# A change to a kernel

A Trainium2 kernel in raw Bass. Each change is traced through the code before it is run; then its result is given, and at the end why.

## The inputs

The reference program's inputs, by name, type and shape:

~~~text
x: float32 [64, 64, 256]
ctx_1024: float32 [64, 256, 256]
mask_Bx1x1xS2_bk0: bool [64, 1, 1, 256]
L0_xattn_Wq: float32 [256, 256]
L0_xattn_Wk: float32 [256, 256]
L0_xattn_Wv: float32 [256, 256]
L0_xattn_Wo: float32 [256, 256]
L0_xattn_rel_bias: float32 [16, 32]
L0_attn_norm_g: float32 [256]
L0_attn_norm_b: float32 [256]
L0_attn_Wq: float32 [256, 1024]
L0_attn_Wkv: float32 [256, 2048]
L0_attn_q_scale: float32 [64]
L0_attn_k_scale: float32 [64]
L0_attn_null_kv: float32 [16, 4, 64]
L0_attn_Wout: float32 [1024, 256]
L0_ffn_wi: float32 [1024, 256]
L0_ffn_bi: float32 [1024]
L0_ffn_wo: float32 [256, 1024]
L0_ffn_bo: float32 [256]
L0_ffn_lora_A: float32 [8, 16, 256]
L0_ffn_lora_B: float32 [8, 1024, 16]
L0_ffn_gate_w: float32 [8, 256]
L0_ffn_gate_b: float32 [8]
~~~

## The kernel

This version passes the check below. Parts that the changes do not touch are left out, as marked.

~~~python
from contextlib import ExitStack
import numpy as np
import concourse.bass as bass
from concourse import mybir
F32, F16 = mybir.dt.float32, mybir.dt.float16
I32, U8 = mybir.dt.int32, mybir.dt.uint8
ALU = mybir.AluOpType
ACT = mybir.ActivationFunctionType
AX = mybir.AxisListType.X
P = 128
B, TQ, TK, D = 64, 64, 256, 256
BU = P // TQ
UNITS = B // BU
KD = D // P
XH, XD = 16, D // 16
XPAIRS = XH // 2
XTILES = BU * XPAIRS
NBUCKET, DIAGS = 32, TQ + TK
AH, AD, NNULL = 16, 64, 2
# ... lines 20 to 31 left out
TURN_LAG = 3
PV_LAG = 2
QUAD = 4
S_BUFS, PT_BUFS = TURN_LAG + 1, 2 * QUAD
SLOTS = range(-14, 2 * (XTILES + TURN_LAG + PV_LAG))
SLOT = dict(
# ... lines 38 to 47 left out
    dve_x_residual=(-12,), dve_x_split_turned=(-14,), dve_a_residual=(-9,), dve_x_split_k=(-14, -14),
    dve_x_spread_q=(-13,), dve_f_stats=(-7,), dve_a_stats=(-11, -10), dve_f_norm=(-6,), dve_a_norm=(-11, -8),
    dve_f_split_turned=(-3,), dve_a_split_turned=(-8, 0), dve_a_lengths=(2, 4), dve_a_unit=(8, 10),
# ... lines 51 to 57 stand in the diff
PER_UNIT = dict(
    x_loaded=16, ctx_loaded=16, mask_loaded=16, out_stored=16,
# ... lines 60 to 67 stand in the diff
    aq_turned=2, aq_spread=2, ak_turned=2, ak_placed=2, as_done=4, as_biased=4, a_soft=10,
    a_exp=2, ap_turned=4, ap_copied=4, apv_done=2, apv_hi=2, apv_copied=2, ao_done=1, x2_ready=1,
    f_kept=1, f_stats=2, f_rstd=2, f_normed=1, f_turned=1, f_turned_copied=2, z_done=1,
# ... lines 71 to 73 left out
ONCE = ("consts", "rel_loaded", "first_consts", "table_stored", "table_loaded", "set_pe", "set_act", "set_dve", "set_pool",
        "half", "staged0", "staged1", "split_hi", "split_lo")
def constants():
    r = np.arange(DIAGS) - (TQ - 1)
    far = 8 + sum((np.abs(r) >= t).astype(np.int64) for t in (12, 16, 23, 32, 46, 64, 91))
    bucket = (r > 0) * 16 + np.where(np.abs(r) < 8, np.abs(r), far)
    onehot = (bucket[None, :] == np.arange(NBUCKET)[:, None]).astype(np.float32)
    start = 2.0 ** (-2.0 ** (-(np.log2(AH) - 3)))
    slopes = np.array([start * start ** i for i in range(AH)], dtype=np.float32)
    q = np.arange(TQ)[:, None]
    col = np.concatenate([NNULL + np.arange(TQ), np.arange(NNULL)])[None, :]
    dist = -np.abs(col - (q + NNULL)).astype(np.float32)
    alibi = slopes[None, :, None] * dist[:, None, :]
# ... lines 87 to 100 stand in the diff
            return ctx.enter_context(nc.sbuf_tensor(name, shape, dt))
        def bank(name):
            return ctx.enter_context(nc.psum_tensor(name, [P, 512], F32))
        sem = {n: ctx.enter_context(nc.semaphore(n)) for n in (*PER_UNIT, *ONCE)}
        def at(name, u, k):
            return u * PER_UNIT[name] + k
        def seen(u):
            return not isinstance(u, int) or u >= 0
# ... lines 109 to 119 left out
        f_wi, f_wo = split("f_wi", [P, KD, FF]), split("f_wo", [P, FC, D])
        f_loraB, f_zw = split("f_loraB", [P, FF]), split("f_zw", [P, KD, P + E])
        f_bi, f_bis = sb("f_bi", [BIAS_ROWS, 2 * P]), sb("f_bis", [BIAS_ROWS, 2 * P], F16)
# ... lines 123 to 129 stand in the diff
        reltab = sb("reltab", [XH, DIAGS])
        bias = sb("bias", [P, XPAIRS, TK])
        nulls = sb("nulls", [AH * NNULL, AD])
        null_sq = sb("null_sq", [AH * NNULL, AD])
        null_len, half = sb("null_len", [AH * NNULL, 2]), sb("half", [P, 2 * AH])
        x_ld, x_res, x_n = sb("x_ld", [P, D]), sb("x_res", [P, D]), sb("x_n", [P, D])
        ctxT, mask32, negm = sb("ctxT", [P, KD, BU, TK]), sb("mask32", [32, BU * TK // 4], I32), sb("negm", [32, BU * TK], F16)
        x_st, x_mv, x_rs = sb("x_st", [P, 6]), sb("x_mv", [P, 2]), sb("x_rs", [P, 2])
        ctxS, xnT = split("ctxS", [P, KD, BU * TK]), split("xnT", [P, KD, P])
        qT, kT = split("qT", [P, KD, BU, 2, TQ]), sb("kT", [P, KD, 2, BU, TK], F16)
        v = sb("v", [P, BU * 2, D])
# ... lines 141 to 149 stand in the diff
        a_st, a_mv, a_rs = sb("a_st", [P, 2, 6]), sb("a_mv", [P, 2, 2]), sb("a_rs", [P, 2, 2])
        aT = split("aT", [P, KD, P])
        a_nT, anT = sb("a_nT", [P, KD, P]), split("anT", [P, KD, P])
# ... lines 153 to 159 left out
        akT = sb("akT", [P, APAIRS, BU, AK])
        av = sb("av", [AK, BU, INNER])
# ... lines 162 to 175 left out
        ps_s = [bank("ps_s0"), bank("ps_s1")]
        ps_t = [bank("ps_t0"), bank("ps_t1")]
        ps_o = bank("ps_o")
# ... lines 179 to 187 left out
        def due(name, s):
            return [n for n, slot in enumerate(SLOT[name]) if slot == s]
# ... lines 190 to 210 left out
        def _(sp):
            def load(u):
                if seen(u - 1):
                    sp.wait_ge(sem["x_normed"], lone(sp, "x_normed", u - 1, 1))
                if seen(u - 1):
                    sp.wait_ge(sem["x_kept"], lone(sp, "x_kept", u - 1, 1))
                sp.dma_start(x_ld[:], io["x"][bass.ts(u, P), :]).then_inc(sem["x_loaded"], 16)
                if seen(u - 1):
                    sp.wait_ge(sem["mask_scaled"], lone(sp, "mask_scaled", u - 1, 1))
                sp.dma_start(mask32[:], io["mask"][bass.ts(u, 1), :].broadcast_to([32, BU * TK // 4])).then_inc(sem["mask_loaded"], 16)
            def load_ctx(u):
                if seen(u - 1):
                    sp.wait_ge(sem["ctx_split"], lone(sp, "ctx_split", u - 1, 2))
                if seen(u - 1):
                    sp.wait_ge(sem["v_done"], lone(sp, "v_done", u - 1, 2))
                sp.dma_start(ctxT[:].rearrange("p c b k -> p (c b k)"),
                             io["ctxT"][bass.ts(u, P), :]).then_inc(sem["ctx_loaded"], 16)
            def stack_mask(u):
                sp.wait_ge(sem["mask_scaled"], lone(sp, "mask_scaled", u, 1))
                if seen(u - 1):
                    sp.wait_ge(sem["scores_done"], lone(sp, "scores_done", u - 1, XTILES))
                sp.dma_start(kst[MASK_ROW:P].rearrange("p n b k -> p n (b k)"),
                             negm[:].unsqueeze(1).broadcast_to([32, XPAIRS, BU * TK])).then_inc(sem["mask_stacked"], 16)
            def get(to, hbm, first, name):
                rows = to.shape[0]
# ... lines 236 to 238 left out
            def stack_k_out(u):
                if seen(u - 1):
                    sp.wait_ge(sem["k_stacked"], lone(sp, "k_stacked", u - 1, 32))
                sp.wait_ge(sem["k_copied"], lone(sp, "k_copied", u, 2))
                sp.dma_start(k_hbm.ap().rearrange("g k p n -> p (g k) n"),
                             kT[:].rearrange("p g k b n -> p (g k) (b n)")).then_inc(sem["k_out"], 16)
            def stack_q_out(u):
                if seen(u - 1):
                    sp.wait_ge(sem["q_stacked"], lone(sp, "q_stacked", u - 1, 32))
                for k, done in enumerate(("q_hi", "q_spread")):
                    sp.wait_ge(sem[done], lone(sp, done, u, 1))
                    sp.dma_start(q_hbm.ap()[:, k].rearrange("g p n -> p g n"),
                                 qT[:, k].rearrange("p g b h q -> p g (b h q)")).then_inc(sem["q_out"], 16)
            def stack_k_in(u):
                if seen(u - 1):
                    sp.wait_ge(sem["scores_done"], lone(sp, "scores_done", u - 1, XTILES))
                sp.wait_ge(sem["k_out"], lone(sp, "k_out", u, 16))
                get(kst[0:32], k_hbm, 0, "k_stacked")
                get(kst[32:96], k_hbm, 0, "k_stacked")
            def stack_q_in(u):
                if seen(u - 1):
                    sp.wait_ge(sem["scores_done"], lone(sp, "scores_done", u - 1, XTILES))
                sp.wait_ge(sem["q_out"], lone(sp, "q_out", u, 32))
                get(qst[0:64], q_hbm, 0, "q_stacked")
                get(qst[64:96], q_hbm, 0, "q_stacked")
            def const(dst, src):
                sp.dma_start(dst, src).then_inc(sem["consts"], 16)
                const.n += 1
            const.n = 0
            def piece(n):
                if n >= 2:
                    sp.wait_ge(sem["split_lo"], n - 1)
                name, first, cols, _ = pieces[n]
                src = io[name][:, first:first + cols].rearrange("(c p) n -> p c n", p=P)
                to = staged(n)[0].rearrange("p (c n) -> p c n", n=cols)
                sp.dma_start(to, src).then_inc(sem["staged1" if n % 2 else "staged0"], 16)
            sp.dma_start(relT[:], io["relT"]).then_inc(sem["rel_loaded"], 16)
            sp.dma_start(onehot[:], io["c_onehot"]).then_inc(sem["rel_loaded"], 16)
            load(0)
            load_ctx(0)
# ... lines 279 to 285 stand in the diff
            for n in range(2, X_PIECES):
                piece(n)
            sp.wait_ge(sem["table_stored"], 16)
            for h2 in range(2):
                src = bass.AP(table_ap.tensor, h2 * TQ * DIAGS + TQ - 1,
                              [[DIAGS - 1, TQ], [2 * TQ * DIAGS, XPAIRS], [1, TK]])
                sp.dma_start(bias[h2 * TQ:(h2 + 1) * TQ, :, :], src).then_inc(sem["table_loaded"], 16)
            const(nulls[:], io["null_k"])
            const(av[TQ:AK, 0, :], io["null_v"])
            const(av[TQ:AK, 1, :], io["null_v"])
            sp.wait_ge(sem["half"], 2)
            const(f_bi[0:4, :], io["f_bi"])
            const(f_bi[32:BIAS_ROWS, :], io["f_bi"])
            const(f_chunk[:], io["c_chunk"])
            const(f_bo2[:], io["f_bo"].partition_broadcast(P))
            const(f_gb[:], io["f_gb"].partition_broadcast(P))
            const(lower[:], io["c_lower"])
            const(a_g[:], io["a_g"])
            const(a_b[:], io["a_b"])
            for h2 in range(2):
                const(a_qs[h2 * AD:(h2 + 1) * AD, :], io["a_qs"])
                const(a_ks[h2 * AD:(h2 + 1) * AD, :], io["a_ks"])
            const(alibi[:], io["c_alibi"])
            assert const.n == N_CONST
            def step(i, do_x, do_a, do_f):
                if do_x:
# ... lines 312 to 323 left out
                if do_f:
                    u = i - 2
                    sp.wait_ge(sem["out_ready"], lone(sp, "out_ready", u, 1))
                    sp.dma_start(out[bass.ts(u, P), :], f_out[:]).then_inc(sem["out_stored"], 16)
            steps(sp, step)
            sp.wait_ge(sem["out_stored"], 16 * UNITS)
        ALL_CONST = 16 * N_CONST
        @block.tensor
        def _(pe):
            mm, turn = nc.tensor.matmul, nc.tensor.transpose
            def mm3(to, left, right, start, stop, **flags):
                mm(to, left(0), right(0), start=start, stop=False, **flags)
                mm(to, left(0), right(1), start=False, stop=False, **flags)
                return mm(to, left(1), right(0), start=False, stop=stop, **flags)
            def setup_table():
                pe.wait_ge(sem["rel_loaded"], 32)
                mm(ps_s[0][0:XH, 0:DIAGS], relT[:], onehot[:], start=True, stop=True)\
                    .then_inc(sem["set_pe"], 1)
                pe.wait_ge(sem["set_dve"], 1)
            def setup_nulls():
                pe.wait_ge(sem["consts"], ALL_CONST)
                pe.wait_ge(sem["set_pool"], 3)
                turn(ps_a[0][0:AD, 0:AH * NNULL], nulls[:], ident[0:32, 0:32])\
                    .then_inc(sem["set_pe"], 1)
                pe.wait_ge(sem["set_act"], 1)
            def x_k(u, g):
                if isinstance(u, int) and u == 0:
# ... lines 351 to 358 stand in the diff
                last.then_inc(sem["k_done"], 1)
            def x_v(u, n):
                if isinstance(u, int) and u == 0:
                    pe.wait_ge(sem["split_lo"], 2)
                if seen(u - 1):
                    pe.wait_ge(sem["probs_copied"], at("probs_copied", u - 1, XTILES - 1 + n))
# ... lines 365 to 371 left out
            def x_turn(u):
# ... lines 373 to 375 left out
                for c in range(KD):
                    last = turn(ps_f[:, c * P:(c + 1) * P], x_n[:, c * P:(c + 1) * P], ident[:])
# ... lines 378 to 388 left out
            def x_scores(u, t):
# ... lines 390 to 395 left out
                elif t >= 2:
                    pe.wait_ge(sem["biased"], at("biased", u, t - 1))
# ... lines 398 to 404 stand in the diff
                    pe.wait_ge(sem["probs_copied"], at("probs_copied", u, t - 1))
                for c in range(2):
                    last = turn(ps_t[t % 2][:, c * P:(c + 1) * P], S[:, t % S_BUFS, c * P:(c + 1) * P], ident[:])
                last.then_inc(sem["probs_turned"], 1)
            def x_pv(u, n):
                b, g = n // KD, n % KD
                pe.wait_ge(sem["probs_copied"], at("probs_copied", u, QUAD * (n + 1)))
# ... lines 412 to 415 left out
                o = ps_o[:, (g * BU + b) * P:(g * BU + b + 1) * P]
                for c in range(2):
                    for p4 in range(QUAD):
                        pair = QUAD * g + p4
# ... lines 420 to 425 stand in the diff
                    last = mm3(ps_o[:, 0:D], lambda k: oT[:, k, g].rearrange("p b q -> p (b q)"),
                               lambda k: wo[:, k, g, :], g == 0, g == KD - 1)
                last.then_inc(sem["xo_done"], 1)
            def a_turn(u, n):
# ... lines 430 to 436 left out
                for c in range(KD):
                    last = turn(ps_a[0][:, (n * KD + c) * P:(n * KD + c + 1) * P],
                                src[:, c * P:(c + 1) * P], ident[:])
# ... lines 440 to 563 left out
            pe.wait_ge(sem["first_consts"], 32)
            pe.wait_ge(sem["half"], 4)
            def step(i, do_x, do_a, do_f):
# ... lines 567 to 571 left out
                for s in SLOTS:
# ... lines 573 to 614 left out
                    if do_f:
                        for n in due("pe_f_first", s):
                            f_first(uf, n)
                        for n in due("pe_f_second", s):
                            f_second(uf, n)
# ... lines 620 to 625 stand in the diff
                        if s % 2 == 1 and 0 <= t - TURN_LAG < XTILES:
                            x_turn_probs(i, t - TURN_LAG)
                        if s % 2 == 1 and 0 <= t - TURN_LAG - PV_LAG and (t - TURN_LAG - PV_LAG) % QUAD == QUAD - 1:
                            x_pv(i, (t - TURN_LAG - PV_LAG) // QUAD)
            steps(pe, step)
        @block.scalar
        def _(act):
            go = nc.scalar.activation
            def setup_nulls():
# ... lines 635 to 637 left out
                for h2 in range(2):
                    for b in range(BU):
                        last = go(akT[h2 * AD:(h2 + 1) * AD, :, b, TQ:AK], src[:, h2], ACT.Copy)
                last.then_inc(sem["set_act"], 1)
            def split_hi(n):
                act.wait_ge(sem["staged1" if n % 2 else "staged0"], 16 * (n // 2 + 1))
                src, hi, _ = staged(n)
                go(hi, src, ACT.Copy, scale=UP).then_inc(sem["split_hi"], 1)
            def x_split_ctx(u):
# ... lines 647 to 649 left out
                go(ctxS[:, 0].rearrange("p c n -> p (c n)"), ctxT[:].rearrange("p c b k -> p (c b k)"),
                   ACT.Copy).then_inc(sem["ctx_split"], 1)
            def x_copy_turned(u):
                act.wait_ge(sem["x_turned"], at("x_turned", u, 1))
                go(xnT[:, 0].rearrange("p c t -> p (c t)"), ps_f[:, 0:2 * P], ACT.Copy)\
                    .then_inc(sem["x_turned_copied"], 1)
            def x_copy_k(u, g):
# ... lines 657 to 660 left out
                go(kT[:, g, 0].rearrange("p b k -> p (b k)"), ps_s[g][:], ACT.Copy, scale=DOWN)\
                    .then_inc(sem["k_hi"], 1)
            def x_spread_q(u):
# ... lines 664 to 666 left out
                q = ps_f[:, 256:512].rearrange("p (n q) -> p n q", q=TQ)
                for h2 in range(2):
                    rows = slice(h2 * 64, h2 * 64 + 64)
                    last = go(qT[rows, 0, :, :, h2].rearrange("p g b q -> p (g b) q"), q[rows], ACT.Copy, scale=DOWN)
# ... lines 671 to 676 stand in the diff
                act.wait_ge(sem["probs_turned"], at("probs_turned", u, t + 1))
                if t % QUAD == 0:
                    n = t // QUAD
                    if n >= 2:
                        act.wait_ge(sem["pv_done"], at("pv_done", u, n - 1))
                    elif seen(u - 1):
                        act.wait_ge(sem["pv_done"], at("pv_done", u - 1, XTILES // QUAD - 1 + n))
                go(pT[:, t % PT_BUFS].rearrange("p c m -> p (c m)"), ps_t[t % 2][:, 0:2 * P], ACT.Copy)\
                    .then_inc(sem["probs_copied"], 1)
            def x_copy_v(u, n):
                if n == 0:
                    if seen(u - 1):
                        act.wait_ge(sem["pv_done"], at("pv_done", u - 1, XTILES // QUAD))
# ... lines 690 to 704 stand in the diff
                   ACT.Copy).then_inc(sem["merged"], 1)
            def a_copy_turned(u, n):
                act.wait_ge(sem["a_turned"], at("a_turned", u, n + 1))
                if n == 0:
                    if seen(u - 1):
                        act.wait_ge(sem["av_done"], at("av_done", u - 1, 2))
                    go(aT[:, 0].rearrange("p c t -> p (c t)"), ps_a[0][:, 0:2 * P], ACT.Copy)\
                        .then_inc(sem["ax_split"], 1)
                else:
                    if seen(u - 1):
                        act.wait_ge(sem["aq_done"], at("aq_done", u - 1, 2))
                    for c in range(KD):
                        last = go(a_nT[:, c, :], ps_a[0][:, (2 + c) * P:(3 + c) * P], ACT.Identity,
                                  bias=a_b[:, c:c + 1], scale=a_g[:, c:c + 1])
                    last.then_inc(sem["a_turned_copied"], 1)
                    act.wait_ge(sem["a_turned_copied"], at("a_turned_copied", u, 1))
                    go(anT[:, 0].rearrange("p c t -> p (c t)"), a_nT[:].rearrange("p c t -> p (c t)"), ACT.Copy)\
                        .then_inc(sem["an_split"], 1)
            def a_copy_raw(u, which, n):
# ... lines 724 to 728 left out
                go(a_raw[:, which, 8 * n:8 * n + 8, :].rearrange("p h d -> p (h d)"),
                   ps_a[1 - n][:], ACT.Copy, scale=DOWN).then_inc(sem[copied], 1)
                if seen(u - 1) and n == 0:
                    act.wait_ge(sem["a_sumsq"], at("a_sumsq", u - 1, which + 1))
                go(a_sq[:, which, 8 * n:8 * n + 8, :].rearrange("p h d -> p (h d)"),
                   ps_a[1 - n][:], ACT.Square, scale=DOWN).then_inc(sem["a_squared"], 1)
            def a_copy_v(u, n):
# ... lines 736 to 739 left out
                for b in range(BU):
                    go(av[0:TQ, b, n * 512:(n + 1) * 512], ps_a[1 - n][b * TQ:(b + 1) * TQ, :],
                       ACT.Copy, scale=DOWN).then_inc(sem["av_copied"], 1)
            def a_exp(u, half):
                act.wait_ge(sem["a_soft"], at("a_soft", u, 2 * half + 2))
                s = aS[:, 8 * half:8 * half + 8, :].rearrange("p h k -> p (h k)")
                go(s, s, ACT.Exp).then_inc(sem["a_exp"], 1)
            def a_copy_probs(u, n):
# ... lines 748 to 751 left out
                go(apT[:, 4 * n:4 * n + 4, :].rearrange("k h t -> k (h t)"), ps_a[(n + 1) % 2][0:AK, :],
                   ACT.Copy).then_inc(sem["ap_copied"], 1)
# ... lines 754 to 788 left out
            def a_spread(u, n):
# ... lines 790 to 793 left out
                for h2 in range(2):
                    rows = slice(h2 * AD, (h2 + 1) * AD)
# ... lines 796 to 798 left out
            def step(i, do_x, do_a, do_f):
# ... lines 800 to 805 left out
                for s in SLOTS:
# ... lines 807 to 849 left out
                    if do_x:
                        t = s // 2
                        if s % 2 == 0 and 0 <= t < XTILES:
# ... lines 853 to 865 stand in the diff
        def _(dve):
            tt, ts, stt = nc.vector.tensor_tensor, nc.vector.tensor_scalar, nc.vector.scalar_tensor_tensor
            def setup_table():
                dve.wait_ge(sem["set_pe"], 1)
                nc.vector.tensor_copy(reltab[:], ps_s[0][0:XH, 0:DIAGS]).then_inc(sem["set_dve"], 1)
            def setup():
                dve.wait_ge(sem["consts"], ALL_CONST)
                tt(a_qk[:], a_qs[:], a_ks[:], ALU.mult).then_inc(sem["set_dve"], 1)
                dve.wait_ge(sem["set_dve"], 2)
                ts(a_qk[:], a_qk[:], 8.0, None, ALU.mult).then_inc(sem["set_dve"], 1)
                dve.wait_ge(sem["set_pool"], 1)
                nc.vector.tensor_reduce(null_len[:, 0:1], null_sq[:], AX, ALU.add)\
                    .then_inc(sem["set_dve"], 1)
                ts(f_bo2[:], f_bo2[:], 2.0, None, ALU.mult).then_inc(sem["set_dve"], 1)
                ts(f_bis[:], f_bi[:], UP, None, ALU.mult).then_inc(sem["set_dve"], 1)
                dve.wait_ge(sem["set_dve"], 6)
                stt(f_bis[32:BIAS_ROWS, :], f_bi[32:BIAS_ROWS, :], UP, f_bis[32:BIAS_ROWS, :], ALU.mult, ALU.subtract)\
                    .then_inc(sem["set_dve"], 1)
            def split_lo(n):
                dve.wait_ge(sem["split_hi"], n + 1)
                src, hi, lo = staged(n)
                stt(lo, src, UP, hi, ALU.mult, ALU.subtract).then_inc(sem["split_lo"], 1)
# ... lines 888 to 891 left out
            def norm(src, dst, mv, rs):
                return ts(dst, src, mv[:, 0:1], rs[:, 1:2], ALU.subtract, ALU.mult)
# ... lines 894 to 901 left out
            def rest(to, of, less):
                return tt(to, of, less, ALU.subtract)
            def x_split_turned(u):
                dve.wait_ge(sem["x_turned_copied"], at("x_turned_copied", u, 1))
                flat = [xnT[:, k].rearrange("p c t -> p (c t)") for k in range(2)]
                rest(flat[1], ps_f[:, 0:2 * P], flat[0]).then_inc(sem["x_turned_copied"], 1)
            def x_spread_q(u):
                dve.wait_ge(sem["q_hi"], at("q_hi", u, 1))
                q = ps_f[:, 256:512].rearrange("p (n q) -> p n q", q=TQ)
                for h2 in range(2):
                    rows = slice(h2 * 64, h2 * 64 + 64)
                    hi, lo = (qT[rows, k, :, :, h2].rearrange("p g b q -> p (g b) q") for k in range(2))
                    last = stt(lo, q[rows], DOWN, hi, ALU.mult, ALU.subtract)
                last.then_inc(sem["q_spread"], 1)
            def x_split_k(u, g):
                dve.wait_ge(sem["k_hi"], at("k_hi", u, g + 1))
                hi, lo = (kT[:, g, k].rearrange("p b k -> p (b k)") for k in range(2))
                stt(lo, ps_s[g][:], DOWN, hi, ALU.mult, ALU.subtract).then_inc(sem["k_copied"], 1)
            def x_bias(u, t):
                b, pair = t // XPAIRS, t % XPAIRS
                dve.wait_ge(sem["scores_done"], lone(dve, "scores_done", u, t + 1))
                if t >= S_BUFS:
                    dve.wait_ge(sem["probs_turned"], lone(dve, "probs_turned", u, t - S_BUFS + 1))
                elif seen(u - 1):
                    dve.wait_ge(sem["probs_turned"], lone(dve, "probs_turned", u - 1, last_user(t, S_BUFS) + 1))
                nc.vector.tensor_tensor_reduce(
# ... lines 928 to 945 stand in the diff
                dve.wait_ge(sem["xo_done"], at("xo_done", u, 1))
                dve.wait_ge(sem["x_kept"], at("x_kept", u, 1))
                if seen(u - 1):
                    dve.wait_ge(sem["a_kept"], at("a_kept", u - 1, 1))
                if seen(u - 1):
                    dve.wait_ge(sem["a_normed"], at("a_normed", u - 1, 1))
                stt(x1[:], ps_o[:, 0:D], DOWN, x_res[:], ALU.mult, ALU.add).then_inc(sem["x1_ready"], 1)
# ... lines 953 to 965 left out
            def a_split_turned(u, n):
                if n == 0:
                    dve.wait_ge(sem["ax_split"], at("ax_split", u, 1))
                    rest(aT[:, 1].rearrange("p c t -> p (c t)"), ps_a[0][:, 0:2 * P],
                         aT[:, 0].rearrange("p c t -> p (c t)")).then_inc(sem["ax_split"], 1)
                else:
                    dve.wait_ge(sem["an_split"], at("an_split", u, 1))
                    rest(anT[:, 1], a_nT[:], anT[:, 0]).then_inc(sem["an_split"], 1)
# ... lines 974 to 982 left out
            def a_place_keys(u, n):
# ... lines 984 to 987 left out
                nc.vector.tensor_copy(
                    akT[:, 4 * n:4 * n + 4, :, 0:TQ],
                    ps_a[1 - n][:].rearrange("p (j b t) -> p j b t", j=4, b=BU)).then_inc(sem["ak_placed"], 1)
            def a_bias(u, n):
# ... lines 992 to 995 left out
                tt(aS[:, 4 * n:4 * n + 4, :], ps_a[(n + 1) % 2][:, 0:4 * AK].rearrange("p (h k) -> p h k", h=4),
                   alibi[:, 4 * n:4 * n + 4, :], ALU.add).then_inc(sem["as_biased"], 1)
# ... lines 998 to 1004 left out
            def a_softmax_end(u, part):
                h = slice(8 * part, 8 * part + 8)
                dve.wait_ge(sem["a_exp"], at("a_exp", u, part + 1))
                nc.vector.tensor_reduce(a_sum[:, h], aS[:, h, :], AX, ALU.add).then_inc(sem["a_soft"], 1)
                dve.wait_ge(sem["a_soft"], at("a_soft", u, 4 + 3 * part + 1))
                nc.vector.reciprocal(a_sum[:, h], a_sum[:, h]).then_inc(sem["a_soft"], 1)
# ... lines 1011 to 1013 left out
            def a_split_pv(u, n):
                dve.wait_ge(sem["apv_hi"], at("apv_hi", u, n + 1))
                hi, lo = (aoT[:, k, 4 * n:4 * n + 4, :].rearrange("p c t -> p (c t)") for k in range(2))
                rest(lo, ps_a[1 - n][:], hi).then_inc(sem["apv_copied"], 1)
            def a_residual(u):
# ... lines 1019 to 1024 left out
                stt(x2[:], ps_a[1][:, 0:D], DOWN, a_res[:], ALU.mult, ALU.add).then_inc(sem["x2_ready"], 1)
# ... lines 1026 to 1033 left out
            def f_split_turned(u):
                dve.wait_ge(sem["f_turned_copied"], at("f_turned_copied", u, 1))
                flat = [fT[:, k].rearrange("p c t -> p (c t)") for k in range(2)]
                rest(flat[1], ps_f[:, 0:2 * P], flat[0]).then_inc(sem["f_turned_copied"], 1)
            def f_split_z(u):
                dve.wait_ge(sem["z_turned_copied"], at("z_turned_copied", u, 1))
                flat = [zT[:, k].rearrange("p n t -> p (n t)") for k in range(2)]
                rest(flat[1], ps_f[:, 0:2 * P], flat[0]).then_inc(sem["z_turned_copied"], 1)
            def f_logits(u):
# ... lines 1043 to 1045 left out
                ts(z[:, 0:P], ps_f[:, 0:P], DOWN, None, ALU.mult).then_inc(sem["z_copied"], 1)
                stt(g_s[:], ps_f[:, P:P + E], DOWN, f_gb[:], ALU.mult, ALU.add).then_inc(sem["route"], 1)
# ... lines 1048 to 1050 left out
            def f_route(u):
                dve.wait_ge(sem["f_exp"], at("f_exp", u, 1))
                nc.vector.reciprocal(g_1[:, 2:3], g_1[:, 1:2]).then_inc(sem["route"], 1)
                dve.wait_ge(sem["route"], at("route", u, 3))
                ts(g_s[:], g_e[:], g_1[:, 2:3], None, ALU.mult).then_inc(sem["route"], 1)
# ... lines 1056 to 1059 left out
                tt(g_eq[:], other, mine, ALU.is_equal).then_inc(sem["route"], 1)
                dve.wait_ge(sem["route"], at("route", u, 5))
                tt(g_eq[:], g_eq[:], lower[:], ALU.mult).then_inc(sem["route"], 1)
                dve.wait_ge(sem["route"], at("route", u, 6))
                tt(g_gt[:], g_gt[:], g_eq[:], ALU.add).then_inc(sem["route"], 1)
                dve.wait_ge(sem["route"], at("route", u, 7))
                nc.vector.tensor_reduce(g_rank[:], g_gt[:], AX, ALU.add).then_inc(sem["route"], 1)
# ... lines 1067 to 1077 left out
                for n in range(2):
                    tt(zr[:, n], zs, g_sel[:, n, :].unsqueeze(2).broadcast_to([P, E, R]), ALU.mult)\
                        .then_inc(sem["z_routed"], 1)
                dve.wait_ge(sem["z_routed"], at("z_routed", u, 2))
                tt(zr[:, 2], zr[:, 1], zr[:, 0], ALU.subtract).then_inc(sem["z_routed"], 1)
            def f_second(u, n):
                dve.wait_ge(sem["hid_second"], at("hid_second", u, n + 1))
                h = f_h[:, 4 * n:4 * n + 4, :].rearrange("p c t -> p (c t)")
                stt(h, ps_f[:], 0.0, h, ALU.max, ALU.add).then_inc(sem["hid_ready"], 1)
            def f_split_hid(u, n):
                dve.wait_ge(sem["hid_hi"], at("hid_hi", u, n + 1))
                c = slice(4 * n, 4 * n + 4)
                stt(hT[:, 1, c, :], f_h[:, c, :], DOWN, hT[:, 0, c, :], ALU.mult, ALU.subtract)\
                    .then_inc(sem["hid_split"], 1)
            def f_final(u):
# ... lines 1093 to 1095 left out
                stt(f_out[:], ps_f[:, 0:D], DOWN, f_bo2[:], ALU.mult, ALU.add).then_inc(sem["y_sum"], 1)
                dve.wait_ge(sem["y_sum"], at("y_sum", u, 1))
                dve.wait_ge(sem["f_kept"], at("f_kept", u, 1))
                stt(f_out[:], f_out[:], g_1[:, 3:4], f_res[:], ALU.mult, ALU.add)\
                    .then_inc(sem["out_ready"], 1)
            setup_table()
            x_stats(0)
            split_lo(0)
# ... lines 1104 to 1111 stand in the diff
                for s in SLOTS:
                    if do_a:
                        for n in due("dve_x_residual", s):
                            x_residual(ua)
                    if do_x:
# ... lines 1117 to 1171 left out
                    if ahead:
                        for n in due("dve_x_stats", s):
                            x_stats(i + 1)
                        for n in due("dve_x_norm", s):
                            x_norm(i + 1)
                    if do_x:
# ... lines 1178 to 1185 stand in the diff
                    x_merge(i)
            steps(dve, step)
        @block.gpsimd
        def _(pool):
            tt, ts = nc.gpsimd.tensor_tensor, nc.gpsimd.tensor_scalar
            def setup():
                pool.memset(half[:], -0.5).then_inc(sem["half"], 1)
                pool.memset(f_bi[:], 0.0).then_inc(sem["half"], 1)
                pool.wait_ge(sem["half"], 2)
                pool.memset(qst[MASK_ROW:P], KEEP).then_inc(sem["half"], 1)
# ... lines 1196 to 1210 stand in the diff
                ts(rs[:, 0:1], mv[:, 1:2], EPS, None, ALU.add).then_inc(sem[done], 1)
                pool.wait_ge(sem[done], lone(pool, done, u, 2 * k + 1))
                tt(rs[:, 1:2], rs[:, 0:1], half[:, 0:1], ALU.pow).then_inc(sem[done], 1)
# ... lines 1214 to 1217 left out
            def x_split_ctx(u):
                pool.wait_ge(sem["ctx_split"], lone(pool, "ctx_split", u, 1))
                tt(ctxS[:, 1].rearrange("p c n -> p (c n)"), ctxT[:].rearrange("p c b k -> p (c b k)"),
# ... lines 1221 to 1226 left out
            def x_mask(u):
# ... lines 1228 to 1230 left out
                ts(negm[:], mask32[:].bitcast(U8), KEEP, -KEEP, ALU.mult, ALU.add).then_inc(sem["mask_scaled"], 1)
# ... lines 1232 to 1240 left out
            def a_length(u, which):
# ... lines 1242 to 1245 left out
                ts(ln, ln, 1e-24, None, ALU.max).then_inc(sem["a_len"], 1)
                pool.wait_ge(sem["a_len"], lone(pool, "a_len", u, 2 * which + 1))
                tt(ln, ln, half[:, 0:AH], ALU.pow).then_inc(sem["a_len"], 1)
# ... lines 1249 to 1294 left out
def kernel(**inputs):
# ... lines 1296 to 1321 left out
    io = {k: nc.dram_tensor("in_" + k, val.shape, mybir.dt.from_np(val.dtype), kind="ExternalInput").ap()
# ... lines 1323 to 1327 left out
~~~

## The check

Each version is built for the chip and then run in the instruction-level simulator with its race detector on. The run must end, and the outputs must be finite and agree with the reference within bounds. A version can fail by a data race, a semaphore race, a deadlock, NaN or inf, wrong values, a read of memory that it has not written, or a refusal by the build. The simulator fills memory that was never written with NaN and refuses most reads of bytes that still belong to an earlier tile.

## Change 1, to the kernel above

~~~diff
--- before.py
+++ after.py
@@ -51,7 +51,8 @@
     dve_a_place_keys=(10, 12), dve_a_bias=(17, 17, 18, 20), dve_a_softmax_top=(17, 21),
     dve_a_softmax_end=(21, 21), dve_a_split_pv=(38, 41), dve_f_logits=(2,), dve_f_route=(3,),
     dve_f_split_z=(6,), dve_f_second=(15, 21), dve_f_split_hid=(27, 36), dve_f_final=(41,), dve_x_stats=(31,),
-    dve_x_norm=(33,),
+    dve_x_norm=(33,), dve_x_inv=(33,), pe_x_turn_inv=(34,), act_x_copy_inv=(35,), pe_x_spread_inv=(37,),
+    act_x_copy_weights=(38,),
     pool_f_rstd=(6,), pool_a_rstd=(-1, 0), pool_a_length=(22, 29), pool_x_keep=(-5,), pool_a_keep=(16,),
     pool_f_keep=(1,), pool_x_rstd=(35,), pool_x_mask=(16,), pool_x_split_ctx=(40,),
 )
@@ -60,8 +61,8 @@
     x_stats=2, x_rstd=2, x_normed=1, x_kept=1, x_turned=1, x_turned_copied=2, ctx_split=2, q_done=1,
     q_hi=1, q_spread=1, k_done=2, k_hi=2, k_copied=2, v_done=2, v_copied=2, mask_scaled=1, mask_stacked=16,
     k_out=16, q_out=32, k_stacked=32, q_stacked=32,
-    scores_done=XTILES, biased=XTILES, exp_done=XTILES, recip_done=XTILES, probs_ready=XTILES,
-    probs_turned=XTILES, probs_copied=XTILES, pv_done=XTILES // QUAD, merge_a=1, merge_b=2, merged=2, xo_done=1,
+    scores_done=XTILES, biased=XTILES, exp_done=XTILES, inv_ready=1, inv_turned=1, inv_copied=1, weights_done=1, weights_copied=1,
+    probs_turned=XTILES, probs_copied=XTILES, pv_done=XTILES // QUAD, weighted=1, summed=1, merged=2, xo_done=1,
     x1_ready=1,
     a_kept=1, a_stats=4, a_rstd=4, a_normed=2, a_turned=2, a_turned_copied=1, ax_split=2, an_split=2, aq_done=2, ak_done=2,
     av_done=2, aq_copied=2, ak_copied=2, av_copied=4, a_squared=4, a_sumsq=2, a_len=4, a_unit=2,
@@ -87,14 +88,14 @@
     alibi = np.where((col > q + NNULL)[:, None, :], np.float32(-MASKED), alibi)
     alibi = np.tile(alibi, (BU, 1, 1)).astype(np.float32)
     row = np.arange(P)
-    parity = (row[:, None] // XD % 2 == np.arange(2)[None, :]).astype(np.float32)
+    pick = ((row[:, None, None] % 32 == row // 32) & (row // XD % 2 == np.arange(2)[:, None])).astype(np.float32)
     lower = np.tile((np.arange(E)[None, :] < np.arange(E)[:, None]).astype(np.float32)[None],
                     (P, 1, 1))
     chunk = np.zeros((BIAS_ROWS, 4, P), dtype=np.float16)
     for j in range(4):
         chunk[[j, 32 + j], j, :] = 1
     return dict(c_chunk=chunk, c_ident=np.eye(P, dtype=np.float32), c_onehot=onehot, c_alibi=alibi,
-                c_parity=parity, c_lower=lower)
+                c_pick=pick, c_lower=lower)
 def build(nc, io, out):
     with ExitStack() as ctx:
         def sb(name, shape, dt=F32):
@@ -123,7 +124,7 @@
         f_chunk = sb("f_chunk", [BIAS_ROWS, 4, P], F16)
         f_bo2, f_gb = sb("f_bo2", [P, D]), sb("f_gb", [P, E])
         ident, alibi = sb("ident", [P, P]), sb("alibi", [P, AH, AK])
-        parity = sb("parity", [P, 2])
+        pick = sb("pick", [P, 2, P])
         lower = sb("lower", [P, E, E])
         a_g, a_b, a_qs, a_ks = sb("a_g", [P, KD]), sb("a_b", [P, KD]), sb("a_qs", [P, 1]), sb("a_ks", [P, 1])
         relT, onehot = sb("relT", [NBUCKET, XH]), sb("onehot", [NBUCKET, DIAGS])
@@ -141,9 +142,10 @@
         qst = sb("qst", [P, XPAIRS, BU, 2 * TQ], F16)
         kst = sb("kst", [P, XPAIRS, BU, TK], F16)
         S = sb("S", [P, S_BUFS, TK])
-        x_nmx, x_sum, x_inv = sb("x_nmx", [P, XTILES]), sb("x_sum", [P, XTILES]), sb("x_inv", [P, XTILES])
+        x_nmx, x_sum, x_inv = sb("x_nmx", [P, XTILES]), sb("x_sum", [P, XTILES]), sb("x_inv", [P, P])
+        x_invT, weights = sb("x_invT", [P, P]), sb("weights", [P, 2 * BU * 2 * TQ])
         pT = sb("pT", [P, PT_BUFS, 2, P])
-        o_half, o_sum = sb("o_half", [P, KD, BU, TQ]), sb("o_sum", [P, KD, BU, TQ])
+        o_all, o_sum = sb("o_all", [P, KD, BU, 2, TQ]), sb("o_sum", [P, KD, BU, TQ])
         oT = split("oT", [P, KD, BU, TQ])
         x1 = sb("x1", [P, D])
         a_res, a_x, a_n = sb("a_res", [P, D]), sb("a_x", [P, D]), sb("a_n", [P, D])
@@ -279,7 +281,7 @@
             piece(0)
             piece(1)
             sp.dma_start(ident[:], io["c_ident"]).then_inc(sem["first_consts"], 16)
-            sp.dma_start(parity[:], io["c_parity"]).then_inc(sem["first_consts"], 16)
+            sp.dma_start(pick[:], io["c_pick"]).then_inc(sem["first_consts"], 16)
             sp.wait_ge(sem["set_dve"], 1)
             sp.dma_start(table_ap, reltab[:].unsqueeze(1).broadcast_to([XH, TQ, DIAGS]))\
                 .then_inc(sem["table_stored"], 16)
@@ -351,8 +353,10 @@
                     pe.wait_ge(sem["split_lo"], 1)
                 if g == 0:
                     pe.wait_ge(sem["ctx_split"], at("ctx_split", u, 2))
-                if seen(u - 1):
-                    pe.wait_ge(sem["biased"], at("biased", u - 1, XTILES - 1 + g))
+                if seen(u - 1) and g == 0:
+                    pe.wait_ge(sem["biased"], at("biased", u - 1, XTILES - 1))
+                if seen(u - 1) and g == 1:
+                    pe.wait_ge(sem["weights_copied"], at("weights_copied", u - 1, 1))
                 for c in range(KD):
                     last = mm3(ps_s[g][:], lambda k: wk[:, k, c, g * P:(g + 1) * P],
                                lambda k: ctxS[:, k, c, :], c == 0, c == KD - 1)
@@ -398,7 +402,7 @@
                 mm(ps_s[t % 2][:, 0:TK], qst[:, pair, b, :], kst[:, pair, b, :], start=True, stop=True)\
                     .then_inc(sem["scores_done"], 1)
             def x_turn_probs(u, t):
-                pe.wait_ge(sem["probs_ready"], at("probs_ready", u, t + 1))
+                pe.wait_ge(sem["exp_done"], at("exp_done", u, t + 1))
                 if t < 2:
                     pe.wait_ge(sem["v_copied"], at("v_copied", u, t + 1))
                 else:
@@ -420,6 +424,20 @@
                         last = mm(o[32 * p4:32 * p4 + 32, :], v[:, 2 * b + c, pair * 32:(pair + 1) * 32],
                                   pT[:, (QUAD * n + p4) % PT_BUFS, c, :], start=(c == 0), stop=(c == 1))
                 last.then_inc(sem["pv_done"], 1)
+            def x_turn_inv(u):
+                pe.wait_ge(sem["inv_ready"], at("inv_ready", u, 1))
+                pe.wait_ge(sem["biased"], at("biased", u, XTILES))
+                turn(ps_s[1][:, 0:P], x_inv[:], ident[:]).then_inc(sem["inv_turned"], 1)
+            def x_spread_inv(u):
+                pe.wait_ge(sem["inv_copied"], at("inv_copied", u, 1))
+                for h2 in range(2):
+                    for b in range(BU):
+                        for g in range(KD):
+                            n = ((g * BU + b) * 2 + h2) * TQ
+                            rows = slice(32 * (b * KD + g), 32 * (b * KD + g) + 32)
+                            last = mm(ps_s[1][:, n:n + TQ], pick[rows, h2, :],
+                                      x_invT[rows, h2 * TQ:(h2 + 1) * TQ], start=True, stop=True)
+                last.then_inc(sem["weights_done"], 1)
             def x_out(u):
                 pe.wait_ge(sem["merged"], at("merged", u, 2))
                 for g in range(KD):
@@ -620,6 +638,11 @@
                         for n in due("pe_f_y", s):
                             f_y(uf)
                     if do_x:
+                        for n in due("pe_x_turn_inv", s):
+                            x_turn_inv(i)
+                        for n in due("pe_x_spread_inv", s):
+                            x_spread_inv(i)
+                    if do_x:
                         t = s // 2
                         if s % 2 == 0 and 0 <= t < XTILES:
                             x_scores(i, t)
@@ -671,6 +694,9 @@
                 last.then_inc(sem["q_hi"], 1)
             def x_exp(u, t):
                 act.wait_ge(sem["biased"], at("biased", u, t + 1))
+                if t == 0:
+                    if seen(u - 1):
+                        act.wait_ge(sem["inv_ready"], at("inv_ready", u - 1, 1))
                 go(S[:, t % S_BUFS, :], S[:, t % S_BUFS, :], ACT.Exp, bias=x_nmx[:, t:t + 1], scale=-1.0,
                    accum_out=x_sum[:, t:t + 1]).then_inc(sem["exp_done"], 1)
             def x_copy_probs(u, t):
@@ -690,15 +716,16 @@
                 act.wait_ge(sem["v_done"], at("v_done", u, n + 1))
                 go(v[:, 2 * n:2 * n + 2, :].rearrange("p t d -> p (t d)"), ps_t[n][:], ACT.Copy,
                    scale=DOWN).then_inc(sem["v_copied"], 1)
+            def x_copy_inv(u):
+                act.wait_ge(sem["inv_turned"], at("inv_turned", u, 1))
+                go(x_invT[:], ps_s[1][:, 0:P], ACT.Copy).then_inc(sem["inv_copied"], 1)
+            def x_copy_weights(u):
+                act.wait_ge(sem["weights_done"], at("weights_done", u, 1))
+                if seen(u - 1):
+                    act.wait_ge(sem["weighted"], at("weighted", u - 1, 1))
+                go(weights[:], ps_s[1][:], ACT.Copy).then_inc(sem["weights_copied"], 1)
             def x_merge(u):
-                act.wait_ge(sem["pv_done"], at("pv_done", u, XTILES // QUAD))
-                if seen(u - 1):
-                    act.wait_ge(sem["merge_b"], at("merge_b", u - 1, 2))
-                o = ps_o[:].rearrange("p (g b h q) -> p g b h q", g=KD, b=BU, h=2)
-                go(o_half[:].rearrange("p g b q -> p (g b) q"),
-                   o.rearrange("p g b h q -> p (g b) h q")[:, :, 0, :],
-                   ACT.Copy, scale=parity[:, 0:1]).then_inc(sem["merge_a"], 1)
-                act.wait_ge(sem["merge_b"], at("merge_b", u, 2))
+                act.wait_ge(sem["summed"], at("summed", u, 1))
                 if seen(u - 1):
                     act.wait_ge(sem["xo_done"], at("xo_done", u - 1, 1))
                 go(oT[:, 0].rearrange("p g b q -> p (g b q)"), o_sum[:].rearrange("p g b q -> p (g b q)"),
@@ -853,13 +880,16 @@
                             x_exp(i, t)
                         if s % 2 == 1 and 0 <= t - TURN_LAG < XTILES:
                             x_copy_probs(i, t - TURN_LAG)
+                        for n in due("act_x_copy_inv", s):
+                            x_copy_inv(i)
+                        for n in due("act_x_copy_weights", s):
+                            x_copy_weights(i)
                 if do_x:
                     x_merge(i)
             split_hi(0)
             x_split_ctx(0)
             for n in range(1, X_PIECES):
                 split_hi(n)
-            act.wait_ge(sem["first_consts"], 32)
             act.wait_ge(sem["half"], 4)
             steps(act, step)
         @block.vector
@@ -928,18 +958,20 @@
                     out=S[:, t % S_BUFS, :], in0=ps_s[t % 2][:, 0:TK], in1=bias[:, pair, :], scale=-1.0,
                     scalar=BIG, op0=ALU.add, op1=ALU.min, accum_out=x_nmx[:, t:t + 1])\
                     .then_inc(sem["biased"], 1)
-            def x_scale(u, t):
-                dve.wait_ge(sem["exp_done"], at("exp_done", u, t + 1))
-                nc.vector.reciprocal(x_inv[:, t:t + 1], x_sum[:, t:t + 1]).then_inc(sem["recip_done"], 1)
-                dve.wait_ge(sem["recip_done"], at("recip_done", u, t + 1))
-                ts(S[:, t % S_BUFS, :], S[:, t % S_BUFS, :], x_inv[:, t:t + 1], None, ALU.mult)\
-                    .then_inc(sem["probs_ready"], 1)
+            def x_invert(u):
+                dve.wait_ge(sem["exp_done"], at("exp_done", u, XTILES))
+                if seen(u - 1):
+                    dve.wait_ge(sem["inv_turned"], at("inv_turned", u - 1, 1))
+                nc.vector.reciprocal(x_inv[:].rearrange("p (n w) -> p n w", w=32)[:, :, 0:QUAD],
+                                     x_sum[:].rearrange("p (n w) -> p n w", w=QUAD)).then_inc(sem["inv_ready"], 1)
             def x_merge(u):
-                dve.wait_ge(sem["merge_a"], at("merge_a", u, 1))
-                o = ps_o[:].rearrange("p (g b h q) -> p g b h q", g=KD, b=BU, h=2)
-                for g in range(KD):
-                    stt(o_sum[:, g], o[:, g, :, 1, :], parity[:, 1:2], o_half[:, g], ALU.mult, ALU.add)\
-                        .then_inc(sem["merge_b"], 1)
+                dve.wait_ge(sem["weights_copied"], at("weights_copied", u, 1))
+                dve.wait_ge(sem["pv_done"], at("pv_done", u, XTILES // QUAD))
+                tt(o_all[:].rearrange("p g b h q -> p (g b h q)"), ps_o[:], weights[:], ALU.mult)\
+                    .then_inc(sem["weighted"], 1)
+                dve.wait_ge(sem["weighted"], at("weighted", u, 1))
+                halves = [o_all[:, :, :, h2].rearrange("p g b q -> p (g b) q") for h2 in range(2)]
+                tt(o_sum[:].rearrange("p g b q -> p (g b) q"), halves[0], halves[1], ALU.add).then_inc(sem["summed"], 1)
                 dve.wait_ge(sem["merged"], at("merged", u, 1))
                 rest(oT[:, 1], o_sum[:], oT[:, 0]).then_inc(sem["merged"], 1)
             def x_residual(u):
@@ -1104,8 +1136,8 @@
             x_norm(0)
             for n in range(1, X_PIECES):
                 split_lo(n)
-            dve.wait_ge(sem["first_consts"], 32)
             dve.wait_ge(sem["table_loaded"], 32)
+            dve.wait_ge(sem["half"], 5)
             def step(i, do_x, do_a, do_f):
                 ua, uf = i - 1, i - 2
                 ahead = do_x and not (isinstance(i, int) and i + 1 >= UNITS)
@@ -1178,8 +1210,8 @@
                         t = s // 2
                         if s % 2 == 0 and 0 <= t < XTILES:
                             x_bias(i, t)
-                        if s % 2 == 1 and 0 <= t - 1 < XTILES:
-                            x_scale(i, t - 1)
+                        for n in due("dve_x_inv", s):
+                            x_invert(i)
                 if isinstance(i, int) and i == 0:
                     setup()
                 if do_x:
@@ -1196,15 +1228,17 @@
                 pool.wait_ge(sem["half"], 3)
                 pool.memset(qT[:], 0.0).then_inc(sem["half"], 1)
                 pool.wait_ge(sem["half"], 4)
+                pool.memset(x_inv[:], 0.0).then_inc(sem["half"], 1)
+                pool.wait_ge(sem["half"], 5)
             def setup_nulls():
                 pool.wait_ge(sem["consts"], ALL_CONST)
                 tt(null_sq[:], nulls[:], nulls[:], ALU.mult).then_inc(sem["set_pool"], 1)
                 pool.memset(qz[:], 0.0).then_inc(sem["set_pool"], 1)
                 pool.wait_ge(sem["set_dve"], 4)
                 ts(null_len[:, 1:2], null_len[:, 0:1], 1e-24, None, ALU.max).then_inc(sem["half"], 1)
-                pool.wait_ge(sem["half"], 5)
+                pool.wait_ge(sem["half"], 6)
                 tt(null_len[:, 1:2], null_len[:, 1:2], half[0:32, 0:1], ALU.pow).then_inc(sem["half"], 1)
-                pool.wait_ge(sem["half"], 6)
+                pool.wait_ge(sem["half"], 7)
                 ts(nulls[:], nulls[:], null_len[:, 1:2], None, ALU.mult).then_inc(sem["set_pool"], 1)
             def rstd(u, mv, rs, stats, done, k):
                 pool.wait_ge(sem[stats], lone(pool, stats, u, 2 * k + 2))
~~~

### Trace

1. Hunks in order.
- SLOT: five new slots, dve_x_inv 33, pe_x_turn_inv 34, act_x_copy_inv 35, pe_x_spread_inv 37, act_x_copy_weights 38.
- PER_UNIT: recip_done, probs_ready, merge_a, merge_b leave; inv_ready, inv_turned, inv_copied, weights_done, weights_copied, weighted, summed arrive, one each.
- constants, build: parity becomes pick [128,2,128]; x_inv grows to [128,128]; x_invT, weights [128,512], o_all are new.
- SP: loads pick on first_consts.
- PE x_k: g=1 waits on weights_copied. x_turn_probs waits on exp_done.
- PE x_turn_inv, x_spread_inv: a transpose and eight matmuls into ps_s[1].
- ACT: x_exp gains a wait on inv_ready; x_copy_inv, x_copy_weights read ps_s[1]; x_merge shrinks; the first_consts wait is dropped.
- DVE: x_invert replaces x_scale; x_merge multiplies ps_o by weights; waits on half 5.
- Pool: memset of x_inv; later half counts move by one.

2. Numbers. BU=2, KD=2, XPAIRS=8, XTILES=16, QUAD=4, TQ=64. SLOTS runs -14..41. x_scores, x_bias and x_exp of tile 15 fall in slot 30. x_turn_probs(15) falls in slot 37 (t=18), after x_spread_inv in that slot. x_pv(3) falls in slot 41.

3. Does the half count still agree? Pool increments: half (1), f_bi (2), qst (3), qT (4), x_inv (5), then `wait_ge(half, 5)`. setup_nulls gives 6 and 7, matching the new waits. DVE waits for 5 before its steps, so the zero fill of x_inv precedes the first x_invert. Columns 4..31 of each 32-group are read by the transpose and hold zeros from that memset.

4. Layout. x_invert writes x_inv[p, 32n+w] = 1/x_sum[p, 4n+w], so tile t=4n+w, with n = b*KD+g and w = p4. After the transpose x_invT[32n+w, h2*64+q] holds it. pick[r,h2,m] is 1 when r%32 == m//32 and m//16%2 == h2. Output row m therefore receives the inverse of pair p4=m//32 for head parity h2, else zero. Columns are ((g*BU+b)*2+h2)*64, the same "(g b h q)" order that ps_o has from `o = ps_o[:, (g*BU+b)*P ...]`. Unnormalised exp values go through the transposes and x_pv, are scaled by weights, and the two halves are summed. The arithmetic equals the old parity merge.

5. x_sum and x_inv reuse. x_invert waits `exp_done` at 16, so all sixteen sums are written. x_exp(u,0) waits inv_ready of u-1; later exps follow on ACT behind that wait. x_invert(u) waits inv_turned of u-1 before overwriting x_inv. Both directions are closed.

6. S after x_scale is gone. x_turn_probs waits exp_done t+1, the last writer of S. x_bias still waits probs_turned before rewriting the slot. Nothing else went with x_scale.

7. ps_s[1] across engines. The last reader from the score loop is x_bias(15), count 16; x_turn_inv waits `biased` at XTILES. x_copy_inv waits inv_turned. x_spread_inv waits inv_copied, which also frees columns 0:128. x_copy_weights waits weights_done. x_k(u+1,1) waits weights_copied, which lies behind biased 16 through the chain, so the dropped wait is covered. x_invT is rewritten by x_copy_inv(u+1) after inv_turned(u+1), which PE issues after weights_copied(u) was seen in x_k; that covers the matmul reads of unit u.

8. Are the eight matmuls of x_spread_inv safe against each other? Loop by hand for h2=0:
- b=0,g=0: rows 0:32, columns 0:64.
- b=0,g=1: rows 32:64, columns 256:320.
- b=1,g=0: rows 64:96, columns 128:192.
- b=1,g=1: rows 96:128, columns 384:448.
For h2=1 the same rows write columns 64, 320, 192, 448 onward. Each has K=32, M=128, N=64 in fp32. All write ps_s[1], one bank of 512 fp32, on all 128 partitions, so all four quadrants.

9. The Trainium skill, "TensorE: Matmul & The Clock Gate", states that the row tile is taken from the start partition of lhsT and rhs, at 0/32/64/96, and that K=32 matmuls in distinct row groups run concurrently, starting a few ns apart. Start partitions 0, 32, 64, 96 are thus legal, and consecutive matmuls here sit in four different row tiles. The Trainium skill, "PSUM — Partial Sum Buffer", states that different row tiles may not access one bank at the same time, that software has to synchronise them, and that such writes into one bank and quadrant raise the collision error at four or more fp32 columns. Disjoint columns do not help, since the guard is by bank and quadrant. Between the eight `mm(ps_s[1][:, n:n + TQ], ...)` calls there is no wait; only `last.then_inc(sem["weights_done"], 1)` follows. Start and completion in program order do not stop the writes from overlapping. The second matmul of unit 0 conflicts with the first.

10. Contrast with x_pv: `o[32*p4:32*p4+32, :]` with full 128-row operands uses column tiles on different quadrants, which that PSUM page allows. Every matmul in x_spread_inv has start=True and none accumulates, so cleared written-bits alter no data.

11. New merge. The multiply takes one PSUM input, ps_o, and waits weights_copied and pv_done 4. weights is rewritten only after weighted of u-1. o_all is read after `weighted`; its rewrite at u+1 follows `merged` 1 of unit u, behind summed. o_sum is read by ACT (merged 1) and by `rest` (merged 2); the rewrite at u+1 waits pv_done(u+1), issued on PE, whose x_out(u) waits merged 2, provided x_out(u) precedes those x_pv calls; the slot of x_out is left out. x_out writes ps_o after merged 2, behind the multiply. The waits of x_pv at lines 412 to 415 are left out.

12. Deadlock. DVE slot 33 needs exp 15 (ACT slot 30). PE slot 34 needs inv_ready; ACT 35 needs inv_turned; PE 37 needs inv_copied; ACT 38 needs weights_done. Each producer sits in an earlier slot. x_copy_probs(15) in ACT slot 37 needs x_turn_probs(15), behind x_spread_inv, whose wait was met in slot 35. No cycle forms among the printed lines.

13. Dropped first_consts waits. ACT and DVE read parity only in the old merge. pick is read by PE, which keeps `wait_ge(first_consts, 32)`. Space grows by about 6 KiB per partition (pick 1024, x_inv 448, x_invT 512, weights 2048, o_all 2048 less 1024, about 5 KiB net); the total cannot be formed with the allocations left out.

14. Weighing. The counts, the layout and the cross-engine waits close. The fault of steps 8 and 9 is in every unit and depends on no schedule of other engines: unsynchronised TensorE writes from four row tiles into the single bank ps_s[1], first met in slot 37 of unit 0. A lack of space at build would come earlier but cannot be shown. The forecast is a PSUM bank conflict reported as a race.

Verdict before the run: it fails with a data race (chance of passing: 17 in 100).

### Result

The version failed with a data race.

~~~text
PsumBankConflict: PSUM bank conflict (core 0): PE WRITE(ps_s1) and the earlier PE WRITE(ps_s1) both use PSUM bank 1, partitions 0-31, and nothing orders them: the earlier instruction is PE instruction #123 and engine PE is only synchronized with PE instructions through #122. PSUM collision: two Tensor Engine matmuls from different row tiles (stationary operands at SBUF partitions 0 and 32, tiling mode 32x128) write the same PSUM bank quadrant (partitions 0-127 and 0-127) without ordering. The PE array runs different row tiles of one tiling mode concurrently; on trn2 this is NRT error 1004 (PSUM_COLLISION) at 4 or more fp32 columns per matmul and silently wrong sums at 1-2 columns.
Prior Instruction I-495 :  PE Matmult wait:S[inv_copied]>=1 out=[dt.float32@ps_s1_set:[[512, 128], [1, 64]]] in=[dt.float32@x_invT_set:[[128, 32], [1, 64]], dt.float32@pick_set:[[256, 32], [1, 128]]] start_tensor_calc=True stop_tensor_calc=True tile_size=(32, 128) tile_position=(0, 0) 
Current Instruction I-496 :  PE Matmult out=[dt.float32@ps_s1_set+256:[[512, 128], [1, 64]]] in=[dt.float32@x_invT_set+4096:[[128, 32], [1, 64]], dt.float32@pick_set+8192:[[256, 32], [1, 128]]] start_tensor_calc=True stop_tensor_calc=True tile_size=(32, 128) tile_position=(32, 0) 
~~~

## Trying a fix

Steps 8 and 9 found this: I-495 and I-496 are the first two matmuls of `x_spread_inv`, from row tiles (0, 0) and (32, 0), both writing `ps_s1`. A repair must make each row tile wait for the completion of the one before.

~~~diff
--- before.py
+++ after.py
@@ -62,5 +62,5 @@
     q_hi=1, q_spread=1, k_done=2, k_hi=2, k_copied=2, v_done=2, v_copied=2, mask_scaled=1, mask_stacked=16,
     k_out=16, q_out=32, k_stacked=32, q_stacked=32,
-    scores_done=XTILES, biased=XTILES, exp_done=XTILES, inv_ready=1, inv_turned=1, inv_copied=1, weights_done=1, weights_copied=1,
+    scores_done=XTILES, biased=XTILES, exp_done=XTILES, inv_ready=1, inv_turned=1, inv_copied=1, weights_done=BU * KD, weights_copied=1,
     probs_turned=XTILES, probs_copied=XTILES, pv_done=XTILES // QUAD, weighted=1, summed=1, merged=2, xo_done=1,
     x1_ready=1,
@@ -431,12 +431,14 @@
             def x_spread_inv(u):
                 pe.wait_ge(sem["inv_copied"], at("inv_copied", u, 1))
-                for h2 in range(2):
-                    for b in range(BU):
-                        for g in range(KD):
-                            n = ((g * BU + b) * 2 + h2) * TQ
-                            rows = slice(32 * (b * KD + g), 32 * (b * KD + g) + 32)
-                            last = mm(ps_s[1][:, n:n + TQ], pick[rows, h2, :],
-                                      x_invT[rows, h2 * TQ:(h2 + 1) * TQ], start=True, stop=True)
-                last.then_inc(sem["weights_done"], 1)
+                for r in range(BU * KD):
+                    b, g = r // KD, r % KD
+                    rows = slice(32 * r, 32 * r + 32)
+                    if r > 0:
+                        pe.wait_ge(sem["weights_done"], at("weights_done", u, r))
+                    for h2 in range(2):
+                        n = ((g * BU + b) * 2 + h2) * TQ
+                        last = mm(ps_s[1][:, n:n + TQ], pick[rows, h2, :],
+                                  x_invT[rows, h2 * TQ:(h2 + 1) * TQ], start=True, stop=True)
+                    last.then_inc(sem["weights_done"], 1)
             def x_out(u):
                 pe.wait_ge(sem["merged"], at("merged", u, 2))
@@ -721,5 +723,5 @@
                 go(x_invT[:], ps_s[1][:, 0:P], ACT.Copy).then_inc(sem["inv_copied"], 1)
             def x_copy_weights(u):
-                act.wait_ge(sem["weights_done"], at("weights_done", u, 1))
+                act.wait_ge(sem["weights_done"], at("weights_done", u, BU * KD))
                 if seen(u - 1):
                     act.wait_ge(sem["weighted"], at("weighted", u - 1, 1))
~~~

Both matmuls of one row tile now run together in queue order, and the next tile starts only after the second of them completes. `weights_done` rises by 4 per unit, and `x_copy_weights` waits for all 4. Columns and values are unchanged, and no space is added. The new waits name increments issued just before them, so they form no cycle. The remaining risk is a fault in the left-out schedule, such as where `x_k` stands, that the early stop hid. Chance of passing: 85 in 100.

The patched version passed the check.

The pass confirms that ordering the row tiles removes the reported fault and that no deadlock follows; the patched version was not run on a chip. It cures the fault, and no wait is spare, since every row tile writes all four quadrants of `ps_s[1]`. It gives up the overlap of the four row tiles. The sentence that a repair must make each row tile wait was too strict: row tiles that write different banks do not conflict either, and matmuls of one row tile, as with full 128-row operands, need no wait between them; the patch keeps four row tiles, and all the columns share `ps_s[1]`. Placing `h2` innermost keeps the waits at three per unit, and the rest of the change stays.

## Why change 1 failed

The rule comes from the Trainium skill, "PSUM — Partial Sum Buffer": TensorE writes from different row tiles of one tiling mode into one bank and quadrant need software ordering. At 64 fp32 columns per matmul that means error 1004 on a chip (not run). Before the change `parity` selected the halves on ACT and DVE, so the merge had no matmul with 32-row operands.

The trace in hindsight. The forecast was right, by the right cause. Steps 8 and 9 decided it.

Step 13 says first that space "grows by about 6 KiB" and then gives about 5 KiB net. The second figure holds: 1024 − 8 + 448 + 512 + 2048 + 1024 = 5048 bytes per partition.

The space doubt of steps 13 and 14 is settled, because the build went through. Steps 11 and 12 rested partly on left-out lines, the slot of `x_out` and the waits of `x_pv` among them. The failing run stopped before the first merge, but the patched version keeps the merge and the slots of the change and passed, so the check found no race or deadlock there. No second fault showed.

To carry over. When new matmuls slice their operands at different 32-partition starts, check whether any two from different row tiles of one tiling mode, consecutive or not, write the same PSUM bank and quadrant with neither a wait for the earlier one's completion nor an explicit drain between them. Disjoint columns do not separate row tiles.
